# A change to a kernel

A Trainium2 kernel in raw Bass. Each change is traced through the code before it is run; then its result is given, and at the end why.

## The inputs

From the reference program:

~~~python
kernel_name = 'mk_gnn_preln_d4_gnn_r32_550aa0'
~~~

The reference program's inputs, by name, type and shape:

~~~text
x: float32 [3125, 16]
src: int32 [100000]
dst: int32 [100000]
edge_attr_16: float32 [100000, 16]
edge_weight: float32 [100000]
L0_gnn_W1: float32 [64, 32]
L0_gnn_b1: float32 [64]
L0_gnn_W2: float32 [16, 64]
L0_gnn_b2: float32 [16]
L2_gnn_W_gcn: float32 [48, 16]
L2_gnn_W1: float32 [32, 48]
L2_gnn_b1: float32 [32]
L2_gnn_W2: float32 [16, 32]
L2_gnn_b2: float32 [16]
L3_gnn_W1: float32 [16, 128]
L3_gnn_b1: float32 [128]
L3_gnn_W2: float32 [128, 256]
L3_gnn_b2: float32 [256]
L3_gnn_root: float32 [16, 16]
~~~

## The kernel

This version passes the check below. Parts that the changes do not touch are left out, as marked.

~~~python
from contextlib import ExitStack
import concourse.bass as bass
from concourse import mybir
ALU = mybir.AluOpType
ACT = mybir.ActivationFunctionType
AX_X = mybir.AxisListType.X
F32 = mybir.dt.float32
F16 = mybir.dt.float16
BF16 = mybir.dt.bfloat16
I32 = mybir.dt.int32
N = 3125
C = 16
E = 100000
EP = 125
TILES = E // EP
CT = 16
CHUNKS = TILES // CT
PAIRS = CHUNKS // 2
NP = 112
G = 28
H = 7
LO = NP * G // H
B = LO // NP
FULL = N // NP
TAIL = N - FULL * NP
R0 = 20
OG = 4
HALF = CT // 2
DC = 8
BT = 160
BLOCKS = TILES // BT
BP = BT // (2 * CT)
BZ = 32
MAGIC = float(3 * 2 ** 22)
SCALE16 = 8192.0
EPS = 1e-5
class Chain:
    def __init__(self, engine, sem, base=0):
        self.engine, self.sem, self.base, self.n = engine, sem, base, 0
    def mark(self, ins):
        self.n += 1
        ins.then_inc(self.sem, 1)
    def link(self, ins):
        self.mark(ins)
        self.engine.wait_ge(self.sem, self.base + self.n)
def gnn_program(nc, x, src, dst, edge_attr, edge_weight, w1_0t, b1_0, w2_0t, b2_0,
# ... lines 47 to 49 left out
    PC = wg_t.shape[1]
    H3 = b1_3.shape[0]
    OO = C * C
    table0 = nc.dram_tensor("table0", (NP * G, R0), F32, kind="Internal").ap()
    table1 = nc.dram_tensor("table1", (NP * G, C), F32, kind="Internal").ap()
    table2 = nc.dram_tensor("table2", (NP * G, 2 * C), F16, kind="Internal").ap()
    table2f = nc.dram_tensor("table2f", (NP * G, C), F32, kind="Internal").ap()
    starts = nc.dram_tensor("starts", (E + NP * G, R0), F32, kind="Internal").ap()
    running = nc.dram_tensor("running", (E, C), F32, kind="Internal").ap()
    table3 = nc.dram_tensor("table3", (NP * G, 2 * C), F32, kind="Internal").ap()
    with ExitStack() as ctx:
        def sb(name, shape, dt=F32):
            return ctx.enter_context(nc.sbuf_tensor(name, shape, dt))
        def ps(name, shape=(128, 512)):
            return ctx.enter_context(nc.psum_tensor(name, list(shape), F32))
        def sem(name):
            return ctx.enter_context(nc.semaphore(name))
# ... lines 67 to 87 left out
        same = sb("same", [EP, TILES])
        nxt = sb("nxt", [EP, 1], I32)
        nxt_f = sb("nxt_f", [EP, 1])
        cont = sb("cont", [EP, 1])
# ... lines 92 to 135 left out
        crhs = sb("crhs", [EP, G, C])
        tail = sb("tail", [EP, C])
        istage = sb("istage", [EP, 2, 2, CT], I32)
        gat = sb("gat", [EP, 2, CT, 2 * R0])
# ... lines 140 to 177 left out
        s_dve = sem("s_dve")
# ... lines 179 to 207 left out
        L = range(4)
# ... lines 209 to 230 left out
        def rows_of(table):
            return table.rearrange("(g p) c -> p g c", p=NP)
        dig_p = stat_m[:, :, :, :, :].rearrange("p s a k t -> p (s a k t)")
        dig_g = onehot[:, :, :, :, :].rearrange("p r e o k -> p (r e o k)")
        def digits(s):
            a = dig_p[:, s * 2 * DC * NP:(s + 1) * 2 * DC * NP].rearrange("p (d k t) -> p d k t", d=2, t=DC)
            b = dig_g[:, s * 2 * DC * G:(s + 1) * 2 * DC * G].rearrange("p (d k t) -> p d k t", d=2, t=DC)
            return a, b
        zb = dig_p.bitcast(F32)[:, 0:2 * BT * R0].rearrange("p (b t f) -> p b t f", b=2, f=R0)
        block = ctx.enter_context(nc.Block())
        def numbered(names):
            return {what: n + 1 for n, what in enumerate(names)}
# ... lines 243 to 248 left out
        def _(sp):
# ... lines 250 to 252 left out
            with nc.allow_non_contiguous_dma(reason="one destination for each partition"):
                sp.dma_start(nxt[0:EP - 1, :], dst.rearrange("(p t) -> p t", p=EP)[1:EP, 0:1]).then_inc(s_in, 16)
            sp.dma_start(nx[:, 0:FULL, :], x_groups).then_inc(s_in, 16)
            sp.dma_start(nx[0:TAIL, FULL, :], x_tail).then_inc(s_in, 16)
# ... lines 257 to 282 left out
            def load_attributes(i):
                for s in range(2):
                    sp.wait_ge(s_xt[3], 2 * i + s + 1)
                    sp.dma_start(ea[:, s, :, :].rearrange("p t c -> p (t c)"),
                                 ea_rows[:, bass.ds(i * (2 * CT * C) + s * CT * C, CT * C)]).then_inc(s_ea[s], 16)
            def any_order():
                for n, (table, rows) in enumerate((
                        (table1, nh[:, :, :]),
                        (table2, rows2[:, :, :, :].rearrange("p g a c -> p g (a c)")), (table3, rows_3))):
                    sp.wait_ge(s_rows, n + 2)
                    sp.dma_start(rows_of(table), rows).then_inc(s_tab, 16)
                with sp.Fori(0, PAIRS) as i:
                    load_attributes(i)
# ... lines 296 to 298 left out
                def load_starts(n):
                    sp.wait_ge(s_put, 16 * G * (n + 1))
                    for b in range(BLOCKS):
                        use = n * BLOCKS + b
                        if use >= 2:
                            sp.wait_ge(s_zfree, use - 1)
                        sp.dma_start(zb[0:EP, use % 2, :, :].rearrange("p t f -> p (t f)"),
                                     starts_rows[:, b * BT * R0:(b + 1) * BT * R0]).then_inc(s_z[use % 2], 16)
                def store_running(k, o):
                    sp.wait_ge(s_blk, o + (k * BLOCKS + 1))
                    sp.dma_start(running_rows[:, bass.ds(o * (BT * C), BT * C)],
                                 wide[:, bass.ds(o * BT, BT), :].rearrange("p t c -> p (t c)")).then_inc(s_sd, 16)
# ... lines 311 to 371 left out
            def any_order():
                gather_chunks(0, table0, (0, 1), lambda s, t, d: gat[:, s, t, d * R0:(d + 1) * R0])
                gather_chunks(1, table1, (0, 1), lambda s, t, d: gat[:, s, t, d * R0:d * R0 + C])
                gather_chunks(2, table2, (0,), lambda s, t, d: gat[:, s, t, 0:C].bitcast(F16))
                gather_chunks(3, table3, (0,), lambda s, t, d: gat[:, s, t, 0:2 * C])
            def sorted_order():
                def put_rows(n, table):
                    pool.wait_ge(s_rows, n + 1)
                    for g in range(G):
                        pool.indirect_dma_start(starts, bass.IndirectOffsetOnAxis(first_edge[:, g:g + 1], 0),
                                                rows0[:, g, :], None).then_inc(s_put, 16)
                    pool.wait_ge(s_tab, 16 * (n + 1))
                    pool.indirect_dma_start(first_rows[:, 0:table.shape[1]], None, table,
                                            bass.IndirectOffsetOnAxis(ends[:, 1, 0:1], 0)).then_inc(s_first, 16)
                def get_last(k):
                    pool.wait_ge(s_sd, 16 * BLOCKS * (k + 1))
                    for g in range(G):
                        pool.indirect_dma_start(last_rows[:, g, :], None, running,
                                                bass.IndirectOffsetOnAxis(last_edge[:, g:g + 1], 0)).then_inc(s_last, 16)
                pool.wait_ge(s_pos, 1)
                pool.wait_ge(s_fill, 16)
                put_rows(0, table0)
                gather_chunks(0, table0, (0,), lambda s, t, d: gat[:, s, t, 0:R0])
                get_last(0)
                put_rows(1, table1)
                gather_chunks(1, table1, (0,), lambda s, t, d: gat[:, s, t, 0:C])
                gather_chunks(2, table2f, (0,), lambda s, t, d: gat[:, s, t, 0:C])
                get_last(1)
                gather_chunks(3, table3, (0,), lambda s, t, d: gat[:, s, t, 0:2 * C])
                get_last(2)
            pool.wait_ge(s_flag, 1)
            is_sorted = pool.value_load(flag[0:1, 0:1], min_val=0, max_val=1)
            with pool.If(is_sorted):
                sorted_order()
            with pool.Else():
                any_order()
        @block.scalar
        def _(act):
            def square_root(k, out_ap, in_ap):
                act.wait_ge(s_sq, k)
                nc.scalar.activation(out_ap, in_ap, ACT.Sqrt).then_inc(s_rt, 1)
            square_root(1, stat[:, 2, :], stat[:, 1, :])
            square_root(2, stat[:, 2, :], stat[:, 1, :])
            square_root(3, stat[:, 2, :], stat[:, 1, :])
            def hidden0(s, i2):
                act.wait_ge(s_xt[0], i2 + 1)
                nc.scalar.activation(xt[:, :, :], p_xt[:, 0:4 * EP].rearrange("p (q e) -> p q e", q=4),
                                     ACT.Copy).then_inc(s_xts[0], 1)
                for j in range(4):
                    act.wait_ge(s_hp[0], i2 * 4 + j + 1)
                    nc.scalar.activation(hid[:, j, :], p_hid[j % 2][:, 0:4 * EP], ACT.Relu,
                                         bias=b1c_0[:, 0:1]).then_inc(s_hs[0], 1)
            def messages0(i2, ends_of):
                act.wait_ge(s_ab, i2 + 1)
                nc.scalar.activation(prod[:, :, 0:2, :], ab[:, :, :, :], ACT.Square).then_inc(s_squares, 1)
                act.wait_ge(s_msg, i2 + 1)
                for d in ends_of:
                    last = nc.scalar.activation(part_h[:, 0, d].rearrange("p c t -> p t c"), m[:, :, d, :], ACT.Copy)
                last.then_inc(s_p1, 1)
            def layer0(pack, ends_of):
                pack(0, 0)
                hidden0(0, 0)
                with act.Fori(0, PAIRS - 1) as i:
                    pack(i, 1)
                    hidden0(1, 2 * i + 1)
                    messages0(2 * i, ends_of)
                    pack(i + 1, 0)
                    hidden0(0, 2 * i + 2)
                    messages0(2 * i + 1, ends_of)
                pack(PAIRS - 1, 1)
                hidden0(1, CHUNKS - 1)
                messages0(CHUNKS - 2, ends_of)
                messages0(CHUNKS - 1, ends_of)
            def hidden2(step):
                for q in range(H):
                    act.wait_ge(s_node, step[("hidden", q)])
                    nc.scalar.activation(feat[0:H2, 2, :], p_b[0:H2, 0:LO], ACT.Relu,
                                         bias=b1c_2[:, 0:1]).then_inc(s_feat, 1)
            def layer3():
                with act.Fori(0, PAIRS) as i:
                    for s in range(2):
                        act.wait_ge(s_xt[3], 2 * i + s + 3)
                        nc.scalar.activation(xt[:, 0:2, :], p_xt[:, 0:2 * EP].rearrange("p (u e) -> p u e", u=2),
                                             ACT.Copy).then_inc(s_xts[3], 1)
                        for j in range(4):
                            act.wait_ge(s_hp[3], (2 * i + s) * 4 + j + 1)
                            nc.scalar.activation(hid[:, j, :], p_hid[j % 2][:, 0:4 * EP], ACT.Relu,
                                                 bias=b1c_3[:, 0:1]).then_inc(s_hs[3], 1)
            def any_order():
                def pack(i, s):
                    act.wait_ge(s_gat[0][s], (i + 1) * (2 * CT * 16))
                    nc.scalar.activation(packed[:, s, :, :, :],
                                         gat[:, s, :, :].rearrange("p t (d f) -> p t d f", d=2)[:, :, :, 0:C],
                                         ACT.Copy).then_inc(s_packed, 1)
                layer0(pack, (0, 1))
                square_root(4, stat[:, 2, :], stat[:, 1, :])
                square_root(5, stat[:, 2, :], stat[:, 1, :])
                hidden2(any_step)
                square_root(6, stat[:, 2, :], stat[:, 1, :])
                layer3()
            def sorted_order():
                def pack(i, s):
                    act.wait_ge(s_gat[0][s], (i + 1) * (CT * 16))
                    nc.scalar.activation(packed[:, s, :, 0, :], gat[:, s, :, 0:C], ACT.Copy)
                    nc.scalar.activation(rs[:, s, :], gat[:, s, :, C], ACT.Copy).then_inc(s_gfree[0], 1)
                    nc.scalar.activation(packed[:, s, :, 1, :], wide[:, bass.ds(i * (2 * CT) + s * CT, CT), :],
                                         ACT.Copy).then_inc(s_packed, 1)
                act.wait_ge(s_xd, 1)
                layer0(pack, (0,))
                square_root(4, stat[:, 2, :], stat[:, 1, :])
                square_root(5, stat[:, 2, :], stat[:, 1, :])
                act.sem_inc(s_gfree[2], 2)
                with act.Fori(0, PAIRS) as i:
                    for s in range(2):
                        act.wait_ge(s_gat[2][s], (i + 1) * (CT * 16))
                        nc.scalar.activation(mt[:, :, s, :], gat[:, s, :, 0:C], ACT.Copy).then_inc(s_gfree[2], 1)
                        act.wait_ge(s_gfree[2], 2 * i + s + 3)
                        nc.scalar.activation(wide[:, bass.ds(i * (2 * CT) + s * CT, CT), :], mt[:, :, s, :],
                                             ACT.Copy).then_inc(s_placed, 1)
                hidden2(sorted_step)
                square_root(6, stat[:, 2, :], stat[:, 1, :])
                layer3()
            act.wait_ge(s_flag, 1)
            is_sorted = act.value_load(flag[0:1, 0:1], min_val=0, max_val=1)
            with act.If(is_sorted):
                sorted_order()
            with act.Else():
                any_order()
        @block.vector
        def _(dve):
            step = {}
            v = nc.vector
            c = Chain(dve, s_dve)
            v.memset(nx[:, FULL, :], 0.0)
            v.memset(nxt[:, :], -1)
            v.memset(zero_rows, 0.0)
            v.memset(w1_0[:, :, :], 0.0)
            v.memset(w2_0[:, :], 0.0)
            v.memset(w1z_3[:, :, :], 0.0)
            v.memset(rows0[:, :, C:R0], 0.0)
            v.memset(zeros[:, :], 0.0)
            v.memset(rows3[:, :, :, :], 0.0).then_inc(s_zero, 1)
            dve.wait_ge(s_zero, 1)
            dve.wait_ge(s_in, 80)
            dve.wait_ge(s_const, 8)
            c.link(v.tensor_copy(iota_lo[:, :], iota_lo_i[:, :]))
            c.link(v.tensor_copy(n_f[:, :, :], ends[:, :, :]))
            c.link(v.tensor_scalar(t_f[:, :, :], n_f[:, :, :], -(NP - 1) / 2.0, 1.0 / NP, ALU.add, ALU.mult))
            c.link(v.tensor_scalar(t_f[:, :, :], t_f[:, :, :], MAGIC, None, ALU.add))
            c.link(v.tensor_scalar(t_f[:, :, :], t_f[:, :, :], -MAGIC, None, ALU.add))
            v.tensor_copy(group[:, :, :], t_f[:, :, :])
            c.link(v.scalar_tensor_tensor(place[:, :, :], t_f[:, :, :], -float(NP), n_f[:, :, :], ALU.mult, ALU.add))
            c.link(v.tensor_scalar(t_f[:, :, :], n_f[:, :, :], -(LO - 1) / 2.0, 1.0 / LO, ALU.add, ALU.mult))
            c.link(v.tensor_scalar(t_f[:, :, :], t_f[:, :, :], MAGIC, None, ALU.add))
            c.link(v.tensor_scalar(t_f[:, :, :], t_f[:, :, :], -MAGIC, None, ALU.add))
            for d in range(2):
                v.scalar_tensor_tensor(lo[d], t_f[:, d, :], -float(LO), n_f[:, d, :], ALU.mult, ALU.add)
                v.tensor_tensor(hmask[d], t_f[:, d, :].unsqueeze(1).to_broadcast((EP, H, TILES)),
                                iota_lo[0:EP, 0:H].unsqueeze(2).to_broadcast((EP, H, TILES)), ALU.is_equal)
            v.tensor_copy(iota_kt[:, :, :], iota_kt_i.rearrange("p (k t) -> p k t", t=DC))
            v.tensor_copy(dig_l[:, 0:1], place[:, 1, TILES - 1:TILES])
            v.tensor_copy(dig_l[:, 1:2], group[:, 1, TILES - 1:TILES])
            v.memset(same[:, 0:1], 0.0)
            v.tensor_tensor(same[:, 1:TILES], n_f[:, 1, 1:TILES], n_f[:, 1, 0:TILES - 1], ALU.is_equal)
            c.link(v.tensor_copy(nxt_f[:, :], nxt[:, :]))
            v.tensor_tensor(cont[:, :], nxt_f[:, :], n_f[:, 1, TILES - 1:TILES], ALU.is_equal)
            v.tensor_tensor(viol[:, 1:2], nxt_f[:, :], n_f[:, 1, TILES - 1:TILES], ALU.is_lt)
            c.link(v.tensor_tensor(t_f[:, 1, 1:TILES], n_f[:, 1, 1:TILES], n_f[:, 1, 0:TILES - 1], ALU.is_lt))
            c.link(v.tensor_reduce(viol[:, 0:1], t_f[:, 1, 1:TILES], AX_X, ALU.add))
            c.link(v.tensor_tensor(viol_f[:, :], viol[:, 0:1], viol[:, 1:2], ALU.add))
            dve.sem_inc(s_viol, 1)
            dve.sem_inc(s_cnt_mm, 2)
            with dve.Fori(0, TILES // DC // 2) as i:
                for s in range(2):
                    dve.wait_ge(s_cnt_mm, 2 * i + s + 1)
                    a, b = digits(s)
                    at = bass.ds(i * (2 * DC) + s * DC, DC)
                    for d in range(2):
                        v.tensor_tensor(a[:, d], place[:, d, at].unsqueeze(1).to_broadcast((EP, NP, DC)),
                                        iota_kt[:, :, :], ALU.is_equal)
                        last = v.tensor_tensor(b[:, d], group[:, d, at].unsqueeze(1).to_broadcast((EP, G, DC)),
                                               iota_kt[:, 0:G, :], ALU.is_equal)
                    last.then_inc(s_cnt_oh, 1)
            roots = [0]
            def inverse_root(out_ap, in_ap):
                c.link(v.tensor_copy(stat[:, 1, :], in_ap))
                roots[0] += 1
                dve.sem_inc(s_sq, 1)
                dve.wait_ge(s_rt, roots[0])
                c.link(v.reciprocal(stat[:, 3, :], stat[:, 2, :]))
                c.link(v.tensor_tensor(stat[:, 2, :], stat[:, 3, :], stat[:, 3, :], ALU.mult))
                c.link(v.scalar_tensor_tensor(stat[:, 2, :], stat[:, 2, :], -0.5, stat[:, 1, :], ALU.mult, ALU.mult))
                c.link(v.scalar_tensor_tensor(out_ap, stat[:, 2, :], 1.5, stat[:, 3, :], ALU.add, ALU.mult))
            def over_channels(ap):
                return ap.unsqueeze(2).to_broadcast((NP, G, C))
            def layernorm_relu():
                c.link(v.tensor_reduce(stat[:, 0, :], nx[:, :, :], AX_X, ALU.add))
                c.link(v.tensor_scalar(stat[:, 0, :], stat[:, 0, :], 1.0 / C, None, ALU.mult))
                c.link(v.tensor_tensor(na[:, :, :], nx[:, :, :], over_channels(stat[:, 0, :]), ALU.subtract))
                c.link(v.tensor_tensor(nb[:, :, :], na[:, :, :], na[:, :, :], ALU.mult))
                c.link(v.tensor_reduce(stat[:, 3, :], nb[:, :, :], AX_X, ALU.add))
                c.link(v.tensor_scalar(stat[:, 3, :], stat[:, 3, :], 1.0 / C, EPS, ALU.mult, ALU.add))
                inverse_root(stat[:, 0, :], stat[:, 3, :])
                c.link(v.tensor_tensor(nb[:, :, :], na[:, :, :], over_channels(stat[:, 0, :]), ALU.mult))
                c.link(v.tensor_scalar(nh[:, :, :], nb[:, :, :], 0.0, None, ALU.max))
            def layer_sums(n, what):
                dve.wait_ge(s_done, n + 1)
                v.tensor_copy(accs[:, :], p_acc[0:NP, 0:LO]).then_inc(s_accs, 1)
                dve.wait_ge(s_node, step[what])
                return p_a[0:NP, 0:G * C].rearrange("p (b h c) -> p h b c", b=B, h=H)
            def by_high(t):
                return t[:, :, :].rearrange("p (h b) c -> p h b c", b=B)
            def sums_to(t, n, what):
                c.link(v.tensor_copy(by_high(t), layer_sums(n, what)))
            def onehots(n, chunk, s, g, og, ends_of):
                dve.wait_ge(s_ohfree[n], chunk * (CT // og) + g + 1)
                for k in range(og):
                    for d in ends_of:
                        last = v.tensor_scalar(onehot[:, g % 2, d, k, :], iota_lo[0:EP, :],
                                               lstage[:, s, d, g * og + k:g * og + k + 1], None, ALU.is_equal)
                last.then_inc(s_oh[n], 1)
            def build_onehots(n, chunk, s, ends_of):
                for g in range(CT // OG):
                    onehots(n, chunk, s, g, OG, ends_of)
            def stage_low(i, s, ends_of):
                for d in ends_of:
                    last = v.tensor_scalar(lstage[:, s, d, :], lo[d][:, bass.ds(i * (2 * CT) + s * CT, CT)],
                                           0.0, None, ALU.add)
                return last
            def weigh(out2, part, i, s, d):
                mask = hmask[d][:, :, bass.ds(i * (2 * CT) + s * CT, CT)]
                return v.tensor_tensor(out2.rearrange("p (h c) t -> p h c t", h=H),
                                       part.unsqueeze(1).to_broadcast((EP, H, C, CT)),
                                       mask.unsqueeze(2).to_broadcast((EP, H, C, CT)), ALU.mult)
            def split3(link, msg):
                parts = [part_b[:, q].rearrange("p c t -> p t c") for q in range(3)]
                link(v.tensor_copy(parts[0], msg))
                link(v.tensor_tensor(mt[:, :, 0, :], msg, parts[0], ALU.subtract))
                link(v.tensor_copy(parts[1], mt[:, :, 0, :]))
                link(v.tensor_tensor(parts[2], mt[:, :, 0, :], parts[1], ALU.subtract))
            layernorm_relu()
            dve.wait_ge(s_node, node_step["degrees"])
            c.link(v.tensor_copy(degs[:, :, :], p_a[0:NP, 0:2 * G].rearrange("p (d g) -> p d g", d=2)))
            dve.sem_inc(s_deg, 1)
            c.link(v.tensor_tensor(rdeg[:, :], degs[:, 0, :], degs[:, 1, :], ALU.add))
            c.link(v.tensor_scalar(rdeg[:, :], rdeg[:, :], EPS, None, ALU.max))
            inverse_root(rdeg[:, :], rdeg[:, :])
            c.link(v.tensor_scalar(dis[:, :], degs[:, 1, :], 1.0, None, ALU.add))
            inverse_root(dis[:, :], dis[:, :])
            v.tensor_scalar(rows0[:, :, C], rdeg[:, :], SCALE16, None, ALU.mult)
            v.tensor_copy(rows0[:, :, 0:C], nh[:, :, :]).then_inc(s_rows, 1)
            dve.wait_ge(s_node, node_step["unsorted"])
            v.tensor_scalar(flag[:, :], p_c[0:1, 0:1], 0.5, None, ALU.is_lt).then_inc(s_flag, 1)
            def nodes0():
                c.link(v.tensor_tensor(nb[:, :, :], na[:, :, :], over_channels(rdeg[:, :]), ALU.mult))
                c.link(v.scalar_tensor_tensor(na[:, :, :], nb[:, :, :], 1.0 / SCALE16, nh[:, :, :], ALU.mult, ALU.add))
                c.link(v.scalar_tensor_tensor(nx[:, :, :], na[:, :, :], 0.0, nx[:, :, :], ALU.max, ALU.add))
            def nodes1():
                c.link(v.tensor_tensor(nb[:, :, :], na[:, :, :], nx[:, :, :], ALU.add))
                c.link(v.tensor_scalar(na[:, :, :], nh[:, :, :], -0.2, 1.0, ALU.mult, ALU.add))
                c.link(v.tensor_tensor(ncc[:, :, :], na[:, :, :], nh[:, :, :], ALU.mult))
                c.link(v.scalar_tensor_tensor(na[:, :, :], nh[:, :, :], -1.0, ncc[:, :, :], ALU.add, ALU.mult))
                c.link(v.scalar_tensor_tensor(nx[:, :, :], na[:, :, :], 0.1, nb[:, :, :], ALU.add, ALU.add))
            def nodes2(scale):
                c.link(v.scalar_tensor_tensor(nb[:, :, :], na[:, :, :], scale, ncc[:, :, :], ALU.mult, ALU.add))
                c.link(v.tensor_tensor(na[:, :, :], nb[:, :, :], over_channels(dis[:, :]), ALU.mult))
                dve.sem_inc(s_feat, 1)
                for q in range(H):
                    dve.wait_ge(s_node, step[("turned", q)])
                    v.tensor_copy(feat[0:C, 0, :], p_xt[0:C, 0:LO]).then_inc(s_feat, 1)
                    dve.wait_ge(s_node, step[("features", q)])
                    v.tensor_copy(feat[0:PC, 1, :], p_a[0:PC, 0:LO]).then_inc(s_feat, 1)
                dve.wait_ge(s_node, step[("update", H - 1)])
                c.link(v.tensor_tensor(nb[:, :, :], p_c[0:NP, 0:G * C].rearrange("p (g c) -> p g c", g=G),
                                       b2r_2[:, :].unsqueeze(1).to_broadcast((NP, G, C)), ALU.add))
                c.link(v.tensor_tensor(na[:, :, :], nb[:, :, :], nh[:, :, :], ALU.add))
                c.link(v.tensor_tensor(nx[:, :, :], nx[:, :, :], na[:, :, :], ALU.add))
            def rows_3():
                layernorm_relu()
                dve.sem_inc(s_feat, 1)
                for q in range(H):
                    dve.wait_ge(s_node, step[("turned3", q)])
                    v.tensor_copy(feat[0:C, 0, :], p_xt[0:C, 0:LO]).then_inc(s_feat, 1)
                    dve.wait_ge(s_node, step[("rooted", q)])
                    both = p_a[0:NP, 0:B * 2 * C].rearrange("p (b r c) -> p b r c", b=B, r=2)
                    v.tensor_copy(rows3[:, q * B:(q + 1) * B, 1, :], both[:, :, 0, :])
                    v.tensor_copy(ncc[:, q * B:(q + 1) * B, :], both[:, :, 1, :]).then_inc(s_feat, 1)
                v.tensor_copy(rows3[:, :, 0, :], nh[:, :, :]).then_inc(s_rows, 1)
            def nodes3():
                c.link(v.tensor_tensor(nb[:, :, :], na[:, :, :], ncc[:, :, :], ALU.add))
                c.link(v.tensor_tensor(nx[:, :, :], nx[:, :, :], nb[:, :, :], ALU.add))
                dve.sem_inc(s_rows, 1)
# ... lines 664 to 694 left out
            def messages1(link, i, s, xd):
                xs = gat[:, s, :, 0:C]
                link(v.tensor_scalar(mt[:, :, 0, :], xs, 0.9, 5.0, ALU.mult, ALU.add))
                link(v.scalar_tensor_tensor(mt[:, :, 1, :], xd, 0.1, mt[:, :, 0, :], ALU.mult, ALU.add))
                v.reciprocal(mt[:, :, 0, :], mt[:, :, 1, :])
                link(v.tensor_tensor(m[:, :, 0, :], xs, xd, ALU.mult))
                dve.sem_inc(s_gfree[1], 1)
                link(v.tensor_tensor(m[:, :, 1, :], m[:, :, 0, :], mt[:, :, 0, :], ALU.mult))
                link(v.tensor_tensor(m[:, :, 0, :], m[:, :, 1, :],
                                     ew[:, bass.ds(i * (2 * CT) + s * CT, CT)].unsqueeze(2)
                                     .to_broadcast((EP, CT, C)), ALU.mult))
            def use_weights(link, s, chunk, j, banks):
                dve.wait_ge(s_mlp[3], chunk * HALF + j + 1)
                rows = gat[:, s, :, :].rearrange("p (u j) f -> p j u f", u=2)[:, j, :, 0:C]
                link(v.tensor_tensor(pr[:, :, :, :], p_w[j % banks][0:EP, :].rearrange("p (u i o) -> p u i o", u=2, i=C),
                                     rows.unsqueeze(3).to_broadcast((EP, 2, C, C)), ALU.mult))
                dve.sem_inc(s_mfree[3], 1)
                link(v.tensor_reduce(m[:, :, 0, :].rearrange("p (u j) c -> p j u c", u=2)[:, j],
                                     pr[:, :, :, :].rearrange("p u i o -> p u o i"), AX_X, ALU.add))
# ... lines 714 to 757 left out
                            last = weigh(stat_m[:, s, q], part_b[:, q], i, s, 0)
                        c1.link(last)
                        dve.sem_inc(s_stat[1], 1)
                        build_onehots(1, 2 * i + s, s, (0,))
                    assert c1.n == 2 * STEPS1, c1.n
                sums_to(na, 1, "sums1")
                nodes1()
                layernorm_relu()
                c.link(v.tensor_tensor(ncc[:, :, :], nh[:, :, :], over_channels(dis[:, :]), ALU.mult))
                c.link(v.tensor_scalar(rows2[:, :, 0, :], ncc[:, :, :], SCALE16, None, ALU.mult))
                c.link(v.scalar_tensor_tensor(rows2[:, :, 1, :], ncc[:, :, :], SCALE16, rows2[:, :, 0, :],
                                              ALU.mult, ALU.subtract))
                dve.sem_inc(s_rows, 1)
                dve.sem_inc(s_gfree[2], 2)
                dve.sem_inc(s_ohfree[2], 2)
                dve.sem_inc(s_sfree[2], 2)
                STEPS2 = 2
                with dve.Fori(0, PAIRS) as i:
                    c2 = Chain(dve, s_chain[2], i * (2 * STEPS2))
                    for s in range(2):
                        dve.wait_ge(s_gat[2][s], (i + 1) * (CT * 16))
                        dve.wait_ge(s_sfree[2], 2 * i + s + 1)
                        c2.link(stage_low(i, s, (1,)))
                        halves = gat[:, s, :, 0:C].bitcast(F16)
                        for q in range(2):
                            last = weigh(stat_h[:, s, q], halves[:, :, q * C:(q + 1) * C].rearrange("p t c -> p c t"), i, s, 1)
                        c2.link(last)
                        dve.sem_inc(s_stat[2], 1)
                        dve.sem_inc(s_gfree[2], 1)
                        build_onehots(2, 2 * i + s, s, (1,))
                    assert c2.n == 2 * STEPS2, c2.n
                sums_to(na, 2, "sums2")
                nodes2(1.0 / SCALE16)
                rows_3()
                dve.sem_inc(s_gfree[3], 2)
                dve.sem_inc(s_ohfree[3], 2)
                dve.sem_inc(s_sfree[3], 2)
                dve.sem_inc(s_mfree[3], 2)
                STEPS3 = 2 * HALF + 7
                def weigh_messages(link, i, s, chunk):
                    link(v.tensor_tensor(m[:, :, 1, :], m[:, :, 0, :], gat[:, s, :, C:2 * C], ALU.add))
                    dve.sem_inc(s_gfree[3], 1)
                    split3(link, m[:, :, 1, :])
                    dve.wait_ge(s_sfree[3], chunk + 1)
                    link(stage_low(i, s, (1,)))
                    for q in range(3):
                        last = weigh(stat_m[:, s, q], part_b[:, q], i, s, 1)
                    link(last)
                    dve.sem_inc(s_stat[3], 1)
                def finish_and_begin(link, i, s, chunk, i_next):
                    weigh_messages(link, i, s, chunk)
                    dve.wait_ge(s_gat[3][1 - s], (i_next + 1) * (CT * 16))
                    for g in range(HALF):
                        onehots(3, chunk, s, g, 2, (1,))
                        use_weights(link, 1 - s, chunk + 1, g, 2)
                dve.wait_ge(s_gat[3][0], CT * 16)
                for j in range(HALF):
                    use_weights(c.link, 0, 0, j, 2)
                with dve.Fori(0, PAIRS - 1) as i:
                    c3 = Chain(dve, s_chain[3], i * (2 * STEPS3))
                    finish_and_begin(c3.link, i, 0, 2 * i, i)
                    finish_and_begin(c3.link, i, 1, 2 * i + 1, i + 1)
                    assert c3.n == 2 * STEPS3, c3.n
                finish_and_begin(c.link, PAIRS - 1, 0, CHUNKS - 2, PAIRS - 1)
                weigh_messages(c.link, PAIRS - 1, 1, CHUNKS - 1)
                for g in range(HALF):
                    onehots(3, CHUNKS - 1, 1, g, 2, (1,))
                sums_to(na, 3, "sums3")
                nodes3()
            def sorted_order():
                dve.wait_ge(s_node, step["within"])
                c.link(v.tensor_copy(pos[:, 0, :], p_b[0:NP, G:2 * G]))
                c.link(v.tensor_tensor_scan(pos[:, 1, :], ones[0:NP, 0:G], pos[:, 0, :], 0.0, ALU.mult, ALU.add))
                c.link(v.tensor_tensor(pos[:, 1, :], pos[:, 1, :], pos[:, 0, :], ALU.subtract))
                c.link(v.tensor_tensor(pos[:, 0, :], p_b[0:NP, 0:G], pos[:, 1, :], ALU.add))
                c.link(v.tensor_tensor(pos[:, 1, :], pos[:, 0, :], degs[:, 1, :], ALU.subtract))
                v.tensor_scalar(has[:, :], degs[:, 1, :], 0.5, None, ALU.is_gt)
                c.link(v.tensor_copy(spare[:, :], spare_i[:, :]))
                v.tensor_scalar(last_edge[:, :], pos[:, 0, :], -1.0, 0.0, ALU.add, ALU.max)
                c.link(v.tensor_tensor(pos[:, 1, :], pos[:, 1, :], spare[:, :], ALU.subtract))
                c.link(v.tensor_tensor(pos[:, 1, :], pos[:, 1, :], has[:, :], ALU.mult))
                c.link(v.tensor_tensor(first_edge[:, :], pos[:, 1, :], spare[:, :], ALU.add))
                v.tensor_tensor(oh_place[:, :], dig_l[:, 0:1].to_broadcast((EP, NP)), iota_lo[0:EP, 0:NP], ALU.is_equal)
                c.link(v.tensor_tensor(oh_group[:, :], dig_l[:, 1:2].to_broadcast((EP, G)), iota_lo[0:EP, 0:G],
                                       ALU.is_equal))
                dve.sem_inc(s_pos, 1)
                def spread_rows(n, channels):
                    for b in range(BLOCKS):
                        use = n * BLOCKS + b
                        dve.wait_ge(s_z[use % 2], 16 * (use // 2 + 1))
                        if b == 0:
                            dve.wait_ge(s_first, 16 * (n + 1))
                            c.link(v.tensor_copy(zb[0:EP, use % 2, 0, :], first_rows[:, :]))
                        at = slice(b * BT, (b + 1) * BT)
                        for f in range(channels):
                            before = max(b * BT - 1, 0)
                            if f < C:
                                to, start = wide[:, at, f], wide[:, before, f:f + 1]
                            else:
                                to, start = rd[:, at], rd[:, before:before + 1]
                            last = v.tensor_tensor_scan(to, same[:, at], zb[0:EP, use % 2, :, f],
                                                        start if b else 0.0, ALU.mult, ALU.add)
                        c.link(last)
                        dve.sem_inc(s_zfree, 1)
                def scan_block(link, o):
                    at = bass.ds(o * BT, BT)
                    for f in range(C):
                        last = v.tensor_tensor_scan(wide[:, at, f], same[:, at], wide[:, at, f],
                                                    tail[:, f:f + 1], ALU.mult, ALU.add)
                    link(last)
                    link(v.tensor_scalar(tail[:, :], wide[:, bass.ds(o * BT + BT - 1, 1), :].rearrange("p a c -> p (a c)"),
                                         0.0, None, ALU.add))
                    dve.sem_inc(s_blk, 1)
                def carried_sums(k, what):
                    c.link(v.tensor_scalar(tail[:, :], tail[:, :], cont[:, 0:1], None, ALU.mult))
                    v.tensor_tensor(crhs[:, :, :], oh_group[:, :].unsqueeze(2).to_broadcast((EP, G, C)),
                                    tail[:, :].unsqueeze(1).to_broadcast((EP, G, C)), ALU.mult).then_inc(s_crhs, 1)
                    dve.wait_ge(s_last, 16 * G * (k + 1))
                    c.link(v.tensor_tensor(na[:, :, :], last_rows[:, :, :], over_channels(has[:, :]), ALU.mult))
                    dve.wait_ge(s_node, step[what])
                    c.link(v.tensor_tensor(nb[:, :, :], na[:, :, :],
                                           p_b[0:NP, 0:G * C].rearrange("p (g c) -> p g c", g=G), ALU.add))
                spread_rows(0, C + 1)
                dve.sem_inc(s_xd, 1)
                dve.wait_ge(s_w, 16 * W_LOADS)
                v.memset(tail[:, :], 0.0)
                dve.sem_inc(s_gfree[0], 2)
                dve.sem_inc(s_ohfree[0], 2)
                dve.sem_inc(s_sfree[0], 2)
                dve.sem_inc(s_mfree[0], 2)
                BP = BT // (2 * CT)
                F0 = BP * 2 * 17 + 2
                with dve.Fori(0, BLOCKS) as o:
                    with dve.Fori(0, BP) as k:
                        i = o * BP + k
                        c0 = Chain(dve, s_chain[0], o * F0 + k * 34)
                        for s in range(2):
                            at = bass.ds(i * (2 * CT) + s * CT, CT)
                            messages0(c0.link, s, 2 * i + s, packed[:, s, :, 0, :], packed[:, s, :, 1, :],
                                      rs[:, s, :].unsqueeze(2).to_broadcast((EP, CT, C)),
                                      rd[:, at].unsqueeze(2).to_broadcast((EP, CT, C)), wide[:, at, :])
                            dve.wait_ge(s_p1, 2 * i + s + 1)
                            c0.link(v.tensor_tensor(part_h[:, 1, 0].rearrange("p c t -> p t c"), m[:, :, 0, :],
                                                    part_h[:, 0, 0].rearrange("p c t -> p t c"), ALU.subtract))
                            dve.wait_ge(s_sfree[0], 2 * i + s + 1)
                            c0.link(stage_low(i, s, (0,)))
                            for q in range(2):
                                last = weigh(stat_h[:, s, q], part_h[:, q, 0], i, s, 0)
                            c0.link(last)
                            dve.sem_inc(s_stat[0], 1)
                            build_onehots(0, 2 * i + s, s, (0,))
                        assert c0.n == 34, c0.n
                    cb = Chain(dve, s_chain[0], o * F0 + BP * 34)
                    scan_block(cb.link, o)
                    assert BP * 34 + cb.n == F0
                carried_sums(0, "carry0")
                c.link(v.tensor_tensor(by_high(na), layer_sums(0, "sums0"), by_high(nb), ALU.add))
                nodes0()
                layernorm_relu()
                c.link(v.tensor_copy(rows0[:, :, 0:C], nh[:, :, :]))
                dve.sem_inc(s_rows, 1)
                spread_rows(1, C)
                dve.sem_inc(s_gfree[1], 2)
                dve.sem_inc(s_ohfree[1], 2)
                dve.sem_inc(s_sfree[1], 2)
                STEPS1 = 11
                with dve.Fori(0, PAIRS) as i:
                    c1 = Chain(dve, s_chain[1], i * (2 * STEPS1))
                    for s in range(2):
                        dve.wait_ge(s_gat[1][s], (i + 1) * (CT * 16))
                        messages1(c1.link, i, s, wide[:, bass.ds(i * (2 * CT) + s * CT, CT), :])
                        split3(c1.link, m[:, :, 0, :])
                        dve.wait_ge(s_sfree[1], 2 * i + s + 1)
                        c1.link(stage_low(i, s, (0,)))
                        for q in range(3):
                            last = weigh(stat_m[:, s, q], part_b[:, q], i, s, 0)
                        c1.link(last)
                        dve.sem_inc(s_stat[1], 1)
                        build_onehots(1, 2 * i + s, s, (0,))
                    assert c1.n == 2 * STEPS1, c1.n
                sums_to(na, 1, "sums1")
                nodes1()
                layernorm_relu()
                c.link(v.tensor_tensor(ncc[:, :, :], nh[:, :, :], over_channels(dis[:, :]), ALU.mult))
                v.memset(tail[:, :], 0.0)
                dve.sem_inc(s_rows, 1)
                with dve.Fori(0, BLOCKS) as o:
                    dve.wait_ge(s_placed, (o + 1) * (BT // CT))
                    cb = Chain(dve, s_chain[2], o * 2)
                    scan_block(cb.link, o)
                carried_sums(1, "carry2")
                c.link(v.tensor_copy(na[:, :, :], nb[:, :, :]))
                nodes2(1.0)
                rows_3()
                v.memset(tail[:, :], 0.0)
                dve.sem_inc(s_gfree[3], 2)
                dve.sem_inc(s_mfree[3], 4)
                F3 = BP * 2 * (2 * HALF + 1) + 2
                with dve.Fori(0, BLOCKS) as o:
                    with dve.Fori(0, BP) as k:
                        i = o * BP + k
                        c3 = Chain(dve, s_chain[3], o * F3 + k * (2 * (2 * HALF + 1)))
                        for s in range(2):
                            dve.wait_ge(s_gat[3][s], (i + 1) * (CT * 16))
                            for j in range(HALF):
                                use_weights(c3.link, s, 2 * i + s, j, 4)
                            at = bass.ds(i * (2 * CT) + s * CT, CT)
                            c3.link(v.tensor_tensor(wide[:, at, :], m[:, :, 0, :], gat[:, s, :, C:2 * C], ALU.add))
                            dve.sem_inc(s_gfree[3], 1)
                    cb = Chain(dve, s_chain[3], o * F3 + F3 - 2)
                    scan_block(cb.link, o)
                carried_sums(2, "carry3")
                c.link(v.tensor_copy(na[:, :, :], nb[:, :, :]))
                nodes3()
            steps_before, roots_before = c.n, roots[0]
            dve.wait_ge(s_flag, 1)
            is_sorted = dve.value_load(flag[0:1, 0:1], min_val=0, max_val=1)
            with dve.If(is_sorted):
                step = sorted_step
                sorted_order()
            c.n, roots[0] = steps_before, roots_before
            with dve.Else():
                step = any_step
                any_order()
        @block.tensor
        def _(pe):
            te = nc.tensor
            acc = p_acc[0:NP, 0:LO]
            def clear(last=False):
                return te.matmul(acc, zeros[0:1, 0:NP], zeros[0:1, :], start=not last, stop=last,
                                 skip_group_check=True)
            def turn_sums(n):
                pe.wait_ge(s_accs, n + 1)
                for b in range(B):
                    last = te.transpose(p_a[0:NP, b * NP:(b + 1) * NP], accs[:, b * NP:(b + 1) * NP],
                                        identity[0:NP, 0:NP])
                last.then_inc(s_node, 1)
            def scatter_group(n, chunk, s, g, og, terms, masks):
                pe.wait_ge(s_oh[n], chunk * (CT // og) + g + 1)
                for k in range(og):
                    for d, q in terms:
                        last = te.matmul(acc, masks[:, s, q, :, g * og + k], onehot[:, g % 2, d, k, :],
                                         start=False, stop=False, skip_group_check=True)
                last.then_inc(s_ohfree[n], 1)
            def masks_used(n):
                te.matmul(acc, zeros[0:1, 0:NP], zeros[0:1, :], start=False, stop=False,
                          skip_group_check=True).then_inc(s_sfree[n], 1)
            def scatter(n, chunk, s, terms, masks):
                pe.wait_ge(s_stat[n], chunk + 1)
                for g in range(CT // OG):
                    scatter_group(n, chunk, s, g, OG, terms, masks)
                masks_used(n)
            pe.wait_ge(s_zero, 1)
            te.matmul(p_a[0:NP, 0:2 * G], zeros[0:1, 0:NP], zeros[0:1, 0:2 * G], start=True, stop=False,
                      skip_group_check=True)
            with pe.Fori(0, TILES // DC // 2) as i:
                for s in range(2):
                    pe.wait_ge(s_cnt_oh, 2 * i + s + 1)
                    a, b = digits(s)
                    for d in range(2):
                        for t in range(DC):
                            last = te.matmul(p_a[0:NP, d * G:(d + 1) * G], a[:, d, :, t], b[:, d, :, t],
                                             start=False, stop=False, skip_group_check=True)
                    last.then_inc(s_cnt_mm, 1)
            te.matmul(p_a[0:NP, 0:2 * G], zeros[0:1, 0:NP], zeros[0:1, 0:2 * G], start=False, stop=True,
                      skip_group_check=True).then_inc(s_node, 1)
            pe.wait_ge(s_viol, 1)
            pe.wait_ge(s_const, 8)
            te.matmul(p_c[0:1, 0:1], viol_f[:, :], ones[0:EP, 0:1], start=True, stop=True).then_inc(s_node, 1)
            pe.wait_ge(s_deg, 1)
            te.matmul(p_b[0:NP, 0:G], upper[:, :], degs[:, 1, :], start=True, stop=True)
            te.matmul(p_b[0:NP, G:2 * G], ones[0:NP, :], degs[:, 1, :], start=True, stop=True).then_inc(s_node, 1)
            clear()
            pe.wait_ge(s_w, 16 * W_LOADS)
            pe.wait_ge(s_const, 2)
            def mlp0(i, s, i2):
                pe.wait_ge(s_packed, i2 + 1)
                for q in range(4):
                    last = te.transpose(p_xt[:, q * EP:(q + 1) * EP],
                                        packed[:, s, 4 * q:4 * q + 4, :, :].rearrange("p t d c -> p (t d c)"),
                                        identity[0:EP, 0:EP])
                last.then_inc(s_xt[0], 1)
                pe.wait_ge(s_xts[0], i2 + 1)
                for j in range(4):
                    if j >= 2:
                        pe.wait_ge(s_hs[0], i2 * 4 + j - 1)
                    te.matmul(p_hid[j % 2][:, 0:4 * EP], w1_0[:, j, :],
                              xt[:, :, :].rearrange("p q e -> p (q e)"), start=True, stop=True).then_inc(s_hp[0], 1)
                pe.wait_ge(s_mfree[0], i2 + 1)
                for j in range(4):
                    pe.wait_ge(s_hs[0], i2 * 4 + j + 1)
                    for q in range(4):
                        t = 4 * q + j
                        last = te.matmul(p_ab[s][0:EP, t * 2 * C:(t + 1) * 2 * C], hid[:, j, q * EP:(q + 1) * EP],
                                         w2_0[:, :], start=True, stop=True)
                last.then_inc(s_mlp[0], 1)
            def layer0(terms):
                mlp0(0, 0, 0)
                with pe.Fori(0, PAIRS - 1) as i:
                    mlp0(i, 1, 2 * i + 1)
                    scatter(0, 2 * i, 0, terms, stat_h)
                    mlp0(i + 1, 0, 2 * i + 2)
                    scatter(0, 2 * i + 1, 1, terms, stat_h)
                mlp0(PAIRS - 1, 1, CHUNKS - 1)
                scatter(0, CHUNKS - 2, 0, terms, stat_h)
                scatter(0, CHUNKS - 1, 1, terms, stat_h)
                clear(last=True).then_inc(s_done, 1)
            def scatter_layer(n, terms, masks):
                clear()
                with pe.Fori(0, PAIRS) as i:
                    for s in range(2):
                        scatter(n, 2 * i + s, s, terms, masks)
                clear(last=True).then_inc(s_done, 1)
                turn_sums(n)
            def carry(k):
                pe.wait_ge(s_crhs, k + 1)
                te.matmul(p_b[0:NP, 0:G * C], oh_place[:, :], crhs[:, :, :].rearrange("p g c -> p (g c)"),
                          start=True, stop=True).then_inc(s_node, 1)
            def products2():
                copied = 1
# ... lines 1078 to 1095 left out
            def rows_3():
                copied = 1 + 3 * H
                copied += 1
                pe.wait_ge(s_feat, copied)
                for q in range(H):
                    for b in range(B):
                        last = te.transpose(p_xt[0:C, b * NP:(b + 1) * NP], nh[:, q * B + b, :], identity[0:NP, 0:NP])
                    last.then_inc(s_node, 1)
                    copied += 1
                    pe.wait_ge(s_feat, copied)
                    for b in range(B):
                        last = te.matmul(p_a[0:NP, b * 2 * C:(b + 1) * 2 * C], feat[0:C, 0, b * NP:(b + 1) * NP],
                                         zr_3[:, :, :].rearrange("i r o -> i (r o)"), start=True, stop=True)
                    last.then_inc(s_node, 1)
                    copied += 1
                    pe.wait_ge(s_feat, copied)
            def turn_attributes(i, s):
                pe.wait_ge(s_ea[s], (i + 1) * 16)
                for u in range(2):
                    last = te.transpose(p_xt[:, u * EP:(u + 1) * EP],
                                        ea[:, s, u * HALF:(u + 1) * HALF, :].rearrange("p t c -> p (t c)"),
                                        identity[0:EP, 0:EP])
                last.then_inc(s_xt[3], 1)
            def hidden_sums(jj):
                for k in range(2):
                    last = te.matmul(p_hid[jj % 2][:, k * 2 * EP:(k + 1) * 2 * EP], w1z_3[:, 2 * jj + k, :],
                                     xt[:, 0:2, :].rearrange("p u e -> p (u e)"), start=True, stop=True)
                last.then_inc(s_hp[3], 1)
            def hidden3(i, s, i2):
                turn_attributes(i, s)
                pe.wait_ge(s_xts[3], i2 + 1)
                for jj in range(4):
                    if jj >= 2:
                        pe.wait_ge(s_hs[3], i2 * 4 + jj - 1)
                    hidden_sums(jj)
            def weights3(i2, j, banks):
                pe.wait_ge(s_hs[3], i2 * 4 + j // 2 + 1)
                pe.wait_ge(s_mfree[3], i2 * HALF + j + 1)
                for u in range(2):
                    at = ((j % 2) * 2 + u) * EP
                    last = te.matmul(p_w[j % banks][0:EP, u * OO:(u + 1) * OO], hid[:, j // 2, at:at + EP],
                                     w2s_3[:, :], start=True, stop=True)
                last.then_inc(s_mlp[3], 1)
# ... lines 1139 to 1146 left out
                def scatter_and_weights(chunk, s, i_next):
                    hidden3(i_next, 1 - s, chunk + 1)
                    pe.wait_ge(s_stat[3], chunk + 1)
                    for g in range(HALF):
                        scatter_group(3, chunk, s, g, 2, terms3, stat_m)
                        weights3(chunk + 1, g, 2)
                    masks_used(3)
# ... lines 1154 to 1176 left out
                def chunk3(chunk, i_next, s_next):
                    turn_attributes(i_next, s_next)
                    for jj in range(4):
                        weights3(chunk, 2 * jj, 4)
                        weights3(chunk, 2 * jj + 1, 4)
                        if jj == 0:
                            pe.wait_ge(s_xts[3], chunk + 2)
                        pe.wait_ge(s_hs[3], chunk * 4 + 4 + jj - 1)
                        hidden_sums(jj)
# ... lines 1186 to 1200 left out
W_LOADS = 1 + 4 * 3 + 2 * 3 + 5 + 8 + 4
_INS = ["x", "src", "dst", "edge_attr_16", "edge_weight", "L0_gnn_W1", "L0_gnn_b1", "L0_gnn_W2", "L0_gnn_b2",
        "L2_gnn_W_gcn", "L2_gnn_W1", "L2_gnn_b1", "L2_gnn_W2", "L2_gnn_b2",
        "L3_gnn_W1", "L3_gnn_b1", "L3_gnn_W2", "L3_gnn_b2", "L3_gnn_root"]
_TURNED = {"L0_gnn_W1", "L0_gnn_W2", "L2_gnn_W_gcn", "L2_gnn_W1", "L2_gnn_W2"}
def kernel(**inputs):
# ... lines 1207 to 1212 left out
    for name in _INS:
# ... lines 1214 to 1216 left out
        args.append(nc.dram_tensor(f"in_{name}_dram", a.shape, _mybir.dt.from_np(a.dtype), kind="ExternalInput").ap())
    args.append(nc.dram_tensor("out_0_dram", (N, C), F32, kind="ExternalOutput").ap())
# ... lines 1219 to 1222 left out
~~~

## The check

Each version is built for the chip and then run in the instruction-level simulator with its race detector on. The run must end, and the outputs must be finite and agree with the reference within bounds. A version can fail by a data race, a semaphore race, a deadlock, NaN or inf, wrong values, a read of memory that it has not written, or a refusal by the build. The simulator fills memory that was never written with NaN and refuses most reads of bytes that still belong to an earlier tile.

## Change 1, to the kernel above

~~~diff
--- before.py
+++ after.py
@@ -503,7 +503,7 @@
             v = nc.vector
             c = Chain(dve, s_dve)
             v.memset(nx[:, FULL, :], 0.0)
-            v.memset(nxt[:, :], -1)
+            v.memset(nxt[:, :], NP * G)
             v.memset(zero_rows, 0.0)
             v.memset(w1_0[:, :, :], 0.0)
             v.memset(w2_0[:, :], 0.0)
~~~

### Trace

1. The diff has one hunk. In the vector block, `v.memset(nxt[:, :], -1)` becomes `v.memset(nxt[:, :], NP * G)`. It touches `nxt`, SBUF, shape [125, 1], I32. NP * G = 112 * 28 = 3136. No semaphore, shape or index changes.

2. Who writes `nxt` afterwards? The sync queue issues `sp.dma_start(nxt[0:EP - 1, :], dst.rearrange("(p t) -> p t", p=EP)[1:EP, 0:1]).then_inc(s_in, 16)`. It fills partitions 0..123 with the first destination of partitions 1..124. Partition 124 keeps the memset value, formerly -1, now 3136. The ordering of the DMA against the memset is in lines 250 to 252, left out; the memset keeps its place and its extent, and `s_zero` is still raised by the final memset, so the change does not alter that order.

3. Is the operand legal? The memset writes an int32 tile with a Python integer. 3136 is below 2^24, so an fp32 immediate represents it exactly, and the conversion to int32 is exact. Start and width stay 4 bytes. This closes.

4. Who reads `nxt`? The printed reader is `c.link(v.tensor_copy(nxt_f[:, :], nxt[:, :]))`, giving nxt_f[124] = 3136.0. Two readers follow the link: `cont` with `ALU.is_equal` against `n_f[:, 1, TILES - 1:TILES]`, and `viol[:, 1:2]` with `ALU.is_lt` against the same column.

5. What does `cont` become at partition 124? Its last edge has a destination of at most N - 1 = 3124. Old: -1 == dst is 0. New: 3136 == dst is 0 as well, since 3136 > 3124. So `cont[124]` stays 0, and `carried_sums` still multiplies `tail` of the last partition by 0. Partitions 0..123 read DMA data and are unchanged.

6. What does `viol[:, 1:2]` become at partition 124? Old: -1 < dst holds for every dst >= 0, giving 1. New: 3136 < dst is false, giving 0. This is a real change of value.

7. Where does that go? `viol_f = viol[:, 0:1] + viol[:, 1:2]`, then `te.matmul(p_c[0:1, 0:1], viol_f[:, :], ones[0:EP, 0:1], start=True, stop=True)` sums over 125 partitions. Then `v.tensor_scalar(flag[:, :], p_c[0:1, 0:1], 0.5, None, ALU.is_lt)` sets flag to 1 when the sum is below 0.5. Old: the sum is at least 1 for any input, so flag is always 0 and `any_order` always ran. New: for a sorted dst the sum is 0 and flag is 1, so `sorted_order` runs; for an unsorted dst the sum stays at least 1 and flag stays 0.

8. Which path do the inputs take? `setup_inputs` is not shown. With randomly drawn dst of 100000 edges, inversions abound, flag is 0, and nothing differs. With a sorted dst, the path switches on all engines together, each through `s_flag` and `value_load`. That path must then be sound by itself.

9. Does `sorted_order` hold up where printed? First block of layer 0: Pool fills `starts` at first edges; absent nodes go to spare rows, `E + NP * G` rows existing. `spread_rows` scans `wide = same * previous + zb`; `same[:, 0:1]` is 0, so partition starts take `first_rows`, gathered through `ends[:, 1, 0:1]`. Starts between come from `zb`, zero-filled rows elsewhere (`s_fill`). Second use (n=1) overwrites the same rows, after which channels 0..15 are used.

10. Counts: `spread_rows` uses 5 blocks (800/160), buffer 0 three times in n=0; use 5 is buffer 1 with wait 16*(5//2+1)=48, matching uses 1, 3, 5. `load_starts` waits `use - 1` on `s_zfree`: use 2 needs 1, use 9 needs 8, fine. Layer 0 chain: F0 = 5*34+2 = 172, with `assert c0.n == 34`. Layer 3: 2*8+1 = 17 links per chunk, F3 = 172, base o*172+170 for `scan_block`. `s_placed` wait (o+1)*10 matches 10 chunks per block. These close.

11. Carry across partitions: `carried_sums` adds tail of p where `cont` is 1 to the node of p's last edge through `oh_place`/`oh_group`, and adds `last_rows` times `has`. A node spanning several partitions gets each contribution once. The sums are consistent. Parts of this order in the Pool, sync and tensor blocks are left out.

12. Weighing: the sentinel no longer counts as a violation, and `cont` is unaffected. A sorted input takes a path whose printed counts and `assert`s are coherent; an unsorted one behaves as before. The riskiest new access is the gather and scan of `starts` under the sorted branch, closed by `s_put`, `s_z` and `s_first`. The forecast is a pass.

Verdict before the run: it passes the check (chance of passing: 88 in 100).

### Result

The version failed with a data race.

~~~text
RaceCondition: Single-core race (core 0)
READ(tail) without proper synchronization with prior op WRITE(tail) which is DVE instruction #4325, but this READ is only synchronized with DVE instructions through #4324.
Prior Instruction I-3697 : DVE Memset wait:S[s_dve]>=103 out=[dt.float32@tail_set:[[16, 125], [1, 16]]] mode=Const constant=0 
Current Instruction I-3709 : DVE TensorScalarPtr out=[dt.float32@wide_set:R[DVE_tmp_3720][[12800, 125], [16, 160]]] in=[dt.float32@same_set:R[DVE_tmp_3714][[800, 125], [1, 160]], dt.float32@tail_set:[[16, 125], [1, 1]], dt.float32@wide_set:R[DVE_tmp_3720][[12800, 125], [16, 160]]] op0=AluOpType.mult reverse0=False op1=AluOpType.add reverse1=False apply_transpose=False is_tensor_scalar_addr=False is_scalar_tensor_tensor=True is_tensor_tensor_scan=True negate_second_output=False 
~~~

## Trying a fix

The message sets a READ of `tail` by the DVE scan I-3709 against the memset I-3697, DVE instruction #4325, while the READ is ordered only through #4324. The scan of 160 elements with `same`, `wide` and a `tail` scalar is `scan_block`. Three memsets of `tail` stand in `sorted_order`. In layers 0 and 3 chain links follow before the scan; in layer 2 only `dve.sem_inc(s_rows, 1)` and the wait on `s_placed` do, and ACT's copies count that one. The last link, on `ncc`, precedes the memset. The new `nxt` sentinel lets the flag be 1, which exposes this old gap; it is not itself wrong. The repair must make DVE wait for the memset's completion: linking it does so once, before the loop, leaving `s_chain[2]` alone.

~~~diff
--- before.py
+++ after.py
@@ -940,5 +940,5 @@
                 layernorm_relu()
                 c.link(v.tensor_tensor(ncc[:, :, :], nh[:, :, :], over_channels(dis[:, :]), ALU.mult))
-                v.memset(tail[:, :], 0.0)
+                c.link(v.memset(tail[:, :], 0.0))
                 dve.sem_inc(s_rows, 1)
                 with dve.Fori(0, BLOCKS) as o:
~~~

The link increments `s_dve` when the memset completes, and DVE waits for that before the first `scan_block`; later blocks already wait on the `tail` copy. `c.n` grows by one on the sorted branch only and is restored from `steps_before` before `any_order`. The other two memsets are covered by links. The remaining risk is a second fault in the rest of layer 2 or in layer 3, never reached so far and partly left out; their printed counts agree. Chance of passing: 88 in 100.

The patched version passed the check.

The run confirms that ordering the layer 2 reset cures the race and that no further fault shows in this check; the patched version was not run on a chip. The whole change stays. `dve.sem_inc(s_rows, 1)` now waits for the reset too. Moving the memset above the linked `ncc` multiply would be another place, not run. That left-out parts hold is borne out by the pass alone.

## Why change 1 failed

The Trainium skill's VectorE page says that program order is not enough for a read after a write on the same engine; between this write and this read a wait or an explicit drain was needed. Before the change only the flag, always 0, kept these lines from running.

Harm on a chip is unclear: the stale reads on that page were of consecutive ops, while here the `s_placed` wait stands between and likely lasts long enough; not run.

The trace in hindsight. Step 8 rightly said the sorted path "must then be sound by itself", but steps 9 to 11 tested only counts, buffers and arithmetic. No step visited the three resets of `tail`. Step 11 took `tail` as given, and step 12 forecast a pass because the printed counts and asserts are "coherent", which says nothing about same-engine completion.

The sign was in the printed code: the compute steps just before the layer 2 reset are wrapped in `c.link`, and the reset itself carries no increment.

The access that step 12 named as riskiest, the gather and scan of `starts`, was not the one reported. Steps 5 to 7 stand: `cont` is unchanged and the flag can become 1.

To carry over. When a change lets a previously dead branch run, check in that branch, for each write and later read on the vector engine, that a wait on the completion of the write, or of a later compute instruction of that engine, or an explicit drain, stands between them. A bare memset before a loop that reads it as a scalar operand is one place to look.
